# A change to a kernel

A Trainium2 kernel in Tile for eight cores. Each change is traced through the code before it is run; then its result is given, and at the end why.

## The inputs

From the reference program:

~~~python
kernel_name = 'mk_seq_preln_d1_jaxref_r4_332231'
_drawn_inputs = setup_float32
def setup_float32(seed: int=0):
    np.random.seed(seed)
    _w = jnp.asarray
    def _L0_attn_setup():
        import jax, jax.numpy as jnp
        import numpy as np
        B, S, QD = (2, 1024, 512)
        H, D = (32, 64)
        INNER = H * D
        key = jax.random.key(0)
        ks = jax.random.split(key, 6)
        scale = 1.0 / np.sqrt(QD)
        return {'hidden_states': jax.random.normal(ks[0], (B, S, QD), dtype=jnp.float32), 'Wq': jax.random.normal(ks[1], (QD, INNER), dtype=jnp.float32) * scale, 'Wk': jax.random.normal(ks[2], (QD, INNER), dtype=jnp.float32) * scale, 'Wv': jax.random.normal(ks[3], (QD, INNER), dtype=jnp.float32) * scale, 'Wo': jax.random.normal(ks[4], (INNER, QD), dtype=jnp.float32) * (1.0 / np.sqrt(INNER)), 'bo': jax.random.normal(ks[5], (QD,), dtype=jnp.float32) * 0.01}
    _L0_attn_in = _L0_attn_setup()
    def _L0_ffn_setup():
        import jax, jax.numpy as jnp
        import numpy as np
        E, TOP_K, D, H = (8, 2, 512, 352)
        B, S = (2, 512)
        key = jax.random.key(0)
        ks = jax.random.split(key, 8)
        x = jax.random.normal(ks[0], (B, S, D), dtype=jnp.float32)
        gate_w = jax.random.normal(ks[1], (E, D), dtype=jnp.float32) * (1.0 / np.sqrt(D))
        gate_b = jax.random.normal(ks[2], (E,), dtype=jnp.float32) * 0.01
        bias = jnp.zeros((E,), dtype=jnp.float32)
        w1 = jax.random.normal(ks[3], (E, H, D), dtype=jnp.float32) * (1.0 / np.sqrt(D))
        b1 = jax.random.normal(ks[4], (E, H), dtype=jnp.float32) * 0.01
        w2 = jax.random.normal(ks[5], (E, D, H), dtype=jnp.float32) * (1.0 / np.sqrt(H))
        b2 = jax.random.normal(ks[6], (E, D), dtype=jnp.float32) * 0.01
        return {'x': x, 'gate_w': gate_w, 'gate_b': gate_b, 'bias': bias, 'w1': w1, 'b1': b1, 'w2': w2, 'b2': b2}
    _L0_ffn_in = _L0_ffn_setup()
    _d = {'L0_attn_hidden_states': _L0_attn_in['hidden_states'], 'L0_attn_Wq': _L0_attn_in['Wq'], 'L0_attn_Wk': _L0_attn_in['Wk'], 'L0_attn_Wv': _L0_attn_in['Wv'], 'L0_attn_Wo': _L0_attn_in['Wo'], 'L0_attn_bo': _L0_attn_in['bo'], 'L0_ffn_gate_w': _L0_ffn_in['gate_w'], 'L0_ffn_gate_b': _L0_ffn_in['gate_b'], 'L0_ffn_bias': _L0_ffn_in['bias'], 'L0_ffn_w1': _L0_ffn_in['w1'], 'L0_ffn_b1': _L0_ffn_in['b1'], 'L0_ffn_w2': _L0_ffn_in['w2'], 'L0_ffn_b2': _L0_ffn_in['b2']}
    _x0 = _d['L0_attn_hidden_states']
    _d['L0_attn_hidden_states'] = jax.random.normal(jax.random.fold_in(jax.random.key(0), 1), (1, 2048, 512), dtype=_x0.dtype)
    del _x0
    return _d
def setup_float32(seed=0):
    import zlib
    import numpy as np
    out = dict(_drawn_inputs(seed))
    spreads = {'L0_ffn_bias': (0.0, 0.1)}
    factors = {'L0_ffn_b1': 8.0, 'L0_ffn_b2': 8.0}
    for name, (base, spread) in spreads.items():
        noise = np.random.default_rng([zlib.crc32(name.encode()), seed]).standard_normal(out[name].shape)
        drawn = base * np.exp(spread * noise) if base else spread * noise
        out[name] = jnp.asarray(drawn.astype(out[name].dtype))
    for name, factor in factors.items():
        out[name] = (out[name] * factor).astype(out[name].dtype)
    return out
def setup_inputs():
    return {k: jnp.asarray(v).astype(jnp.bfloat16) for k, v in setup_float32(0).items()}
~~~

## The kernel

This version passes the check below.

~~~python
from contextlib import ExitStack
from concourse import bass, mybir
from concourse.kernels.custom_comms.operand import get_peer_info
from concourse.libnrt import PhysicalAddress, logical_to_physical_core_id
F32 = mybir.dt.float32
BF16 = mybir.dt.bfloat16
U32 = mybir.dt.uint32
ALU = mybir.AluOpType
ACT = mybir.ActivationFunctionType
ENG = mybir.EngineType
CORES = ("core_a", "core_b", "hbm")
G = 2816
NT = 22
def first_of_chip(arm):
    rank = arm.logical % 8
    node = arm.node_id_4
    dst = PhysicalAddress.from_phys(logical_to_physical_core_id(arm.logical - rank, node), node)
    peer = get_peer_info(arm.pa, dst)
    mask, bits = 0, [b for b in range(16) if peer.peer_dma_mask >> b & 1][-8:]
    for b in bits:
        mask |= 1 << b
    assert len(bits) == 8
    return rank, dict(pid=peer.peer_pid, routing_id=peer.peer_routing_id, dma_engine_mask=mask)
def input_shard_spec():
    return {
        "L0_attn_hidden_states": (None, CORES, None),
        "L0_ffn_w1": (None, None, CORES),
        "L0_ffn_w2": (None, CORES, None),
    }
def kernel(tc, ins, outs):
    nc = tc.nc
    x_d = ins["L0_attn_hidden_states"]
    out_d = outs[0]
    def after(later, earlier, why):
        tc.add_manual_dep(later.ins, earlier.ins.name,
                          mybir.DependencyInfo(mybir.DependencyClass.Sync, mybir.DependencyReason.DATA), reason=why)
    def behind(later, earlier):
        tc.add_manual_dep(later.ins, earlier.ins.name,
                          mybir.DependencyInfo(mybir.DependencyClass.NoSync, mybir.DependencyReason.DATA),
                          reason="engine order")
    with ExitStack() as ctx:
        const = ctx.enter_context(tc.tile_pool(name="const", bufs=1))
        big = ctx.enter_context(tc.tile_pool(name="big", bufs=1))
        work = ctx.enter_context(tc.tile_pool(name="work", bufs=2))
        PS = bass.MemoryType.PSUM
        mm = ctx.enter_context(tc.tile_pool(name="mm", bufs=2, space=PS))
        nmp = ctx.enter_context(tc.tile_pool(name="nmp", bufs=2, space=PS))
        tpp = ctx.enter_context(tc.tile_pool(name="tpp", bufs=2, space=PS))
        dram = ctx.enter_context(tc.tile_pool(name="dram", bufs=1, space=bass.MemoryType.DRAM))
        ph1 = tc.alloc_tile_pool(name="ph1", bufs=1)
        kvr = big.tile([128, 1040], BF16, name="kvr")
        kvg = big.tile([128, 16, 65], BF16, name="kvg")
        w1a = big.tile([128, 4, G], BF16, name="w1a")
        w2a = big.tile([128, 8, NT, 64], BF16, name="w2a")
        og = [big.tile([128, 8, 256], BF16, name=f"og{i}") for i in range(4)]
        nc.scalar.preload_act_table_set("silu_and_others")
        warm = const.tile([128, 512], BF16, name="warm")
        warmed = nc.vector.memset(warm[:], 0.0)
        xs = [const.tile([128, 512], BF16, name=f"xs{t}") for t in range(2)]
        for t in range(2):
            nc.sync.dma_start(out=xs[t][:], in_=x_d[0, t * 128:(t + 1) * 128, :])
        w = {}
        def load_w(nm, key, c, pool):
            tl = pool.tile([128, 4, 512], BF16, name=f"{nm}{c}")
            w[nm, c] = tl
            return nc.sync.dma_start(
                out=tl[:], in_=ins[key][:, c * 512:(c + 1) * 512].rearrange("(k p) n -> p k n", p=128))
        w1s = big.tile([128, 11, 2, 64], BF16, name="w1s")
        w2s = big.tile([128, 4, 352], BF16, name="w2s")
        load_w("wk", "L0_attn_Wk", 0, ph1)
        load_w("wv", "L0_attn_Wv", 0, ph1)
        last = None
        gw = const.tile([8, 512], BF16, name="gw")
        b1r = const.tile([128, 128], BF16, name="b1r")
        b2s = const.tile([128, 512], BF16, name="b2s")
        behind(nc.vector.memset(b1r[:], 0.0), warmed)
        nc.vector.memset(b2s[:], 0.0)
        bob = const.tile([128, 512], BF16, name="bob")
        gb2 = const.tile([128, 2, 8], BF16, name="gb2")
        for c in range(1, 4):
            load_w("wk", "L0_attn_Wk", c, ph1)
            if c == 1:
                for a in range(2):
                    nc.sync.dma_start(out=w2s[64 * a:64 * a + 64, :, :],
                                      in_=ins["L0_ffn_w2"][4 * a:4 * a + 4].rearrange("e d h -> d e h"))
            if c == 2:
                for a in range(2):
                    nc.sync.dma_start(
                        out=w1s[:, :, a, :],
                        in_=ins["L0_ffn_w1"][4 * a:4 * a + 4].rearrange("e h d -> (e h) d").rearrange(
                            "(j p) d -> p j d", p=128))
            load_w("wv", "L0_attn_Wv", c, ph1)
            if c == 3:
                nc.sync.dma_start(out=gw[:], in_=ins["L0_ffn_gate_w"][:, :])
                nc.sync.dma_start(out=b1r[0:NT, :], in_=ins["L0_ffn_b1"][:, :].flatten().rearrange("(t p) -> t p", p=128))
                nc.sync.dma_start(out=bob[:], in_=ins["L0_attn_bo"][None, :].to_broadcast([128, 512]))
                nc.sync.dma_start(out=b2s[0:8, :], in_=ins["L0_ffn_b2"][:, :])
                nc.sync.dma_start(out=gb2[:, 0, :], in_=ins["L0_ffn_gate_b"][None, :].to_broadcast([128, 8]))
                nc.sync.dma_start(out=gb2[:, 1, :], in_=ins["L0_ffn_bias"][None, :].to_broadcast([128, 8]))
        for c in range(4):
            last = load_w("wq", "L0_attn_Wq", c, big)
        ident = const.tile([128, 128], BF16, name="ident")
        nc.gpsimd.memset(ident[:], 1.0)
        nc.gpsimd.affine_select(out=ident[:], in_=ident[:], pattern=[[1, 128]], base=0, channel_multiplier=-1,
                                compare_op=ALU.is_equal, fill=0.0)
        neghalf = const.tile([128, 1], F32, name="neghalf")
        nc.gpsimd.memset(neghalf[:], -0.5)
        half = const.tile([128, 1], F32, name="half")
        nc.gpsimd.memset(half[:], 0.5)
        def ln_stats(src):
            st = work.tile([128, 6], F32, name="st")
            mv = work.tile([128, 2], F32, name="mv")
            rs = work.tile([128, 2], F32, name="rs")
            nc.vector.bn_stats(out=st[:], in_=src)
            nc.vector.bn_aggr(out=mv[:], in_=st[:])
            nc.vector.tensor_scalar_add(rs[:, 1:2], mv[:, 1:2], 1e-5)
            nc.gpsimd.tensor_tensor(rs[:, 0:1], rs[:, 1:2], neghalf[:], ALU.pow)
            return mv, rs
        xnT = big.tile([128, 4, 256], BF16, name="xnT")
        xn = []
        rs1 = [const.tile([128, 1], F32, name=f"rs1{t}") for t in range(2)]
        clamp = [const.tile([128, 1], F32, name=f"clamp{t}") for t in range(2)]
        for t in range(2):
            st = work.tile([128, 6], F32, name="st")
            mv = work.tile([128, 2], F32, name="mv")
            first = nc.vector.bn_stats(out=st[:], in_=xs[t][:])
            if t == 1:
                behind(first, centered)
            nc.vector.bn_aggr(out=mv[:], in_=st[:])
            xn.append(work.tile([128, 512], BF16, name="xn"))
            centered = nc.vector.tensor_scalar_sub(xn[t][:], xs[t][:], mv[:, 0:1])
            v = work.tile([128, 1], F32, name="v")
            nc.vector.tensor_scalar_add(v[:], mv[:, 1:2], 1e-5)
            nc.gpsimd.tensor_tensor(rs1[t][:], v[:], neghalf[:], ALU.pow)
            nc.gpsimd.tensor_tensor(clamp[t][:], v[:], half[:], ALU.pow)
            nc.gpsimd.tensor_scalar_mul(clamp[t][:], clamp[t][:], 1e-6)
        K = [ph1.tile([128, 2048], BF16, name=f"K{t}") for t in range(2)]
        V = [ph1.tile([128, 16, 130], BF16, name=f"V{t}") for t in range(2)]
        for t in range(2):
            nc.gpsimd.memset(V[t][:].rearrange("p a (h e) -> p (a h) e", h=2)[:, :, 64:65], 1.0)
        sched = tc.manual_schedule(engines={ENG.PE})
        ctx.enter_context(sched)
        cc = ctx.enter_context(tc.collective(
            replica_groups=[list(range(8))],
            shared_outs=[kvr[:], kvg[:], w1a[:], w2a[:], *[o[:] for o in og]], sems=8))
        s_a2a, s_ag, s_w1, s_w2, *s_o = cc.sems
        ps = mm.tile([128, 512], F32, name="ps")
        for i in range(7):
            nc.tensor.matmul(ps[:], lhsT=warm[:, 0:128], rhs=warm[:], start=True, stop=True)
        def x_tr(t):
            tp = tpp.tile([128, 4, 128], BF16, name="tp")
            for k in range(4):
                nc.tensor.transpose(tp[:, k, :], xn[t][:, k * 128:(k + 1) * 128], ident[:])
            tok = slice(t * 128, t * 128 + 128)
            nc.scalar.copy(out=xnT[:, 0:2, tok], in_=tp[:, 0:2, :])
            if t == 0:
                nc.scalar.copy(out=xnT[:, 2:4, tok], in_=tp[:, 2:4, :])
            else:
                nc.vector.tensor_copy(out=xnT[:, 2:4, tok], in_=tp[:, 2:4, :])
        x_tr(0)
        pay = big.tile([128, 16, 65], BF16, name="pay")
        def proj_k(c):
            for t in range(2):
                ps = mm.tile([128, 512], F32, name="ps")
                for k in range(4):
                    if c == t == 0 and k == 2:
                        x_tr(1)
                    nc.tensor.matmul(ps[:], lhsT=xnT[:, k, t * 128:(t + 1) * 128], rhs=w["wk", c][:, k, :],
                                     start=k == 0, stop=k == 3)
                nc.scalar.activation(out=K[t][:, c * 512:(c + 1) * 512], in_=ps[:], func=ACT.Relu,
                                     scale=rs1[t][:, 0:1])
        def proj_v(c):
            for t in range(2):
                ps = mm.tile([128, 512], F32, name="ps")
                for k in range(4):
                    nc.tensor.matmul(ps[:], lhsT=xnT[:, k, t * 128:(t + 1) * 128], rhs=w["wv", c][:, k, :],
                                     start=k == 0, stop=k == 3)
                nc.vector.tensor_scalar_mul(
                    V[t][:].rearrange("p a (h e) -> p (a h) e", h=2)[:, 8 * c:8 * c + 8, 0:64],
                    ps[:].rearrange("p (a e) -> p a e", a=8), rs1[t][:, 0:1])
        def kvpairs(g):
            ps = nmp.tile([128, 2, 512], F32, name="nm")
            for c in range(2):
                for i in range(4):
                    p = 8 * g + 4 * c + i
                    for t in range(2):
                        for h in range(2):
                            nc.tensor.matmul(ps[64 * h:64 * h + 64, c, 65 * i:65 * i + 65],
                                             lhsT=K[t][:, p * 128 + 64 * h:p * 128 + 64 * h + 64],
                                             rhs=V[t][:, p, 65 * h:65 * h + 65], start=t == 0, stop=t == 1,
                                             tile_position=(0, 64 * h))
            nc.vector.tensor_copy(out=pay[:, 8 * g:8 * g + 8, :].rearrange("p (c a) e -> p c (a e)", c=2),
                                  in_=ps[:, :, 0:260])
        w2t = big.tile([128, NT, 64], BF16, name="w2t")
        w2sf = w2s[:].rearrange("p e h -> p (e h)")
        w1t = big.tile([128, 11, 128], BF16, name="w1t")
        HALVES = ((0, 6), (6, 11))
        def w2_tr(b):
            lo, hi = HALVES[b]
            tp = tpp.tile([128, 6, 128], BF16, name="tp")
            for j in range(lo, hi):
                nc.tensor.transpose(tp[:, j - lo, :], w2sf[:, j * 128:(j + 1) * 128], ident[:])
            nc.scalar.copy(out=w2t[:].rearrange("p (a j) d -> p j a d", a=2)[:, lo:hi, :, :],
                           in_=tp[:, 0:hi - lo, :].rearrange("p j (a d) -> p j a d", a=2))
        def w1_tr(b):
            lo, hi = HALVES[b]
            tp = tpp.tile([128, 6, 128], BF16, name="tp")
            for j in range(lo, hi):
                nc.tensor.transpose(tp[:, j - lo, :], w1s[:, j, :, :].rearrange("p a d -> p (a d)"), ident[:])
            nc.vector.tensor_copy(out=w1t[:, lo:hi, :], in_=tp[:, 0:hi - lo, :])
        proj_k(0)
        proj_v(0)
        proj_k(1)
        proj_v(1)
        w2_tr(0)
        proj_k(2)
        kvpairs(0)
        proj_v(2)
        w2_tr(1)
        proj_k(3)
        proj_v(3)
        n1 = 0
        def send_w1(kk, dep=None):
            a, k = divmod(kk, 4)
            n = cc.remote_dma_broadcast_einops(
                w1a[:, k, a * 1408:a * 1408 + 1408],
                w1t[16 * kk:16 * kk + 16, :, :].rearrange("p j c -> p (j c)"), remote_sem=s_w1,
                repeat="R p c -> S (R p) c")
            if dep is not None:
                after(cc.last_trigger, dep, "behind the loads")
            return n
        selsum = const.tile([128, 16], BF16, name="selsum")
        sel32 = const.tile([128, 16], F32, name="sel32")
        nc.vector.reduce_sum(out=sel32[:], in_=ident[:].rearrange("a (r p) -> a p r", p=16), axis=mybir.AxisListType.X)
        nc.vector.tensor_copy(out=selsum[:], in_=sel32[:])
        iota8 = const.tile([128, 8], F32, name="iota8")
        nc.gpsimd.iota(iota8[:], pattern=[[1, 8]], base=0, channel_multiplier=0, allow_small_or_imprecise_dtypes=True)
        xb = [const.tile([128, 512], F32, name=f"xb{t}") for t in range(2)]
        for t in range(2):
            nc.gpsimd.tensor_add(xb[t][:], xs[t][:], bob[:])
        gb = const.tile([128, 8], F32, name="gb")
        nc.gpsimd.tensor_add(gb[:], gb2[:, 0, :], gb2[:, 1, :])
        gwp = const.tile([128, 4, 8, 16], BF16, name="gwp")
        nc.gpsimd.memset(gwp[:], 0.0)
        nc.gpsimd.tensor_copy(out=gwp[0:8], in_=gw[:].rearrange("e (r k q) -> e k r q", r=8, k=4))
        cT = [const.tile([128, 128], BF16, name=f"cT{t}") for t in range(2)]
        cbl = [const.tile([128, 128], BF16, name=f"cbl{t}") for t in range(2)]
        for t in range(2):
            nc.gpsimd.memset(cbl[t][:], 0.0)
        gwT = const.tile([128, 4, 8], BF16, name="gwT")
        b1T = const.tile([128, NT], F32, name="b1T")
        def small_tr():
            tp = tpp.tile([128, 4 * 8 + NT], F32, name="tp")
            for k in range(4):
                nc.tensor.matmul(tp[:, 8 * k:8 * k + 8], lhsT=gwp[:, k, :, :].rearrange("e r q -> e (r q)"),
                                 rhs=ident[:, 0:8], start=True, stop=True)
            nc.tensor.matmul(tp[:, 32:32 + NT], lhsT=b1r[:], rhs=ident[:, 0:NT], start=True, stop=True)
            nc.vector.tensor_copy(out=gwT[:].rearrange("p a b -> p (a b)"), in_=tp[:, 0:32])
            nc.vector.tensor_copy(out=b1T[:], in_=tp[:, 32:32 + NT])
        qT = big.tile([128, 16, 256], BF16, name="qT")
        def qproj(j):
            ps = mm.tile([128, 2, 256], F32, name="ps")
            for i in range(2):
                p = 2 * j + i
                for k in range(4):
                    nc.tensor.matmul(ps[:, i, :], lhsT=w["wq", p // 4][:, k, (p % 4) * 128:(p % 4 + 1) * 128],
                                     rhs=xnT[:, k, :], start=k == 0, stop=k == 3)
            nc.scalar.activation(out=qT[:, 2 * j:2 * j + 2, :], in_=ps[:], func=ACT.Relu)
        qproj(0)
        kvpairs(1)
        ph1.release()
        ph2 = ctx.enter_context(tc.tile_pool(name="ph2", bufs=1, reuse_waits="tile"))
        wo = []
        for c in range(4):
            wo.append(big.tile([128, 4, 512], BF16, name=f"wo{c}"))
        def load_wo(c, dep=None):
            d = nc.sync.dma_start(
                out=wo[c][:],
                in_=ins["L0_attn_Wo"][c * 512:(c + 1) * 512, :].rearrange("(k p) n -> p k n", p=128))
            if dep is not None:
                after(d, dep, "behind the exchange")
            return d
        load_wo(0)
        n = cc.remote_dma_broadcast_einops(kvr[:], pay[:].rearrange("p a e -> p (a e)"), remote_sem=s_a2a,
                                           rearrange="R (S p) c -> S (R p) c")
        cc.wait_inc(s_a2a, n, acquire=[kvr[:]])
        w1_tr(0)
        qproj(1)
        w1_tr(1)
        qproj(2)
        small_tr()
        n1 = send_w1(0)
        kv16 = big.tile([16, 1040], BF16, name="kv16")
        ps = nmp.tile([128, 2, 512], F32, name="nm")
        ps2 = mm.tile([128, 512], F32, name="ps")
        for i, (lo, n) in enumerate(((0, 512), (512, 512), (1024, 16))):
            o = ps[0:16, i, 0:n] if i < 2 else ps2[0:16, 0:n]
            nc.tensor.matmul(o, lhsT=selsum[:], rhs=kvr[:, lo:lo + n], start=True, stop=True)
        nc.scalar.copy(out=kv16[:, 0:512], in_=ps[0:16, 0, :])
        nc.vector.tensor_copy(out=kv16[:, 512:1024], in_=ps[0:16, 1, :])
        nc.vector.tensor_copy(out=kv16[:, 1024:1040], in_=ps2[0:16, 0:16])
        n = cc.remote_dma_broadcast_einops(kvg[:].rearrange("p a e -> p (a e)"), kv16[:], remote_sem=s_ag,
                                           repeat="R p c -> S (R p) c")
        x2t = cc.last_trigger
        cc.wait_inc(s_ag, n, acquire=[kvg[:]])
        for c in range(1, 4):
            d = load_wo(c, x2t)
        for kk in range(1, 3):
            n1 += send_w1(kk)
        for kk in range(3, 8):
            n1 += send_w1(kk, d)
        cc.wait_inc(s_w1, n1, acquire=[w1a[:]])
        n2 = cc.remote_dma_broadcast_einops(
            w2a[:].rearrange("p r a b -> p r (a b)"), w2t[:].rearrange("p a b -> p (a b)"), remote_sem=s_w2,
            repeat="R p c -> S p R c")
        cc.wait_inc(s_w2, n2, acquire=[w2a[:]])
        qproj(3)
        qproj(4)
        qproj(5)
        aT = [ph2.tile([128, 16, 128], BF16, name=f"aT{t}") for t in range(2)]
        aN = [ph2.tile([128, 16, 2, 64], BF16, name=f"aN{t}") for t in range(2)]
        def attn(t, p0, n):
            ps = nmp.tile([128, 2, 512], F32, name="nm")
            for i in range(n):
                for h in range(2):
                    nc.tensor.matmul(ps[:, h, 65 * i:65 * i + 65],
                                     lhsT=qT[64 * h:64 * h + 64, p0 + i, t * 128:(t + 1) * 128],
                                     rhs=kvg[64 * h:64 * h + 64, p0 + i, :], start=True, stop=True,
                                     tile_position=(64 * h, 0))
            pv = ps[:, :, 0:65 * n].rearrange("p h (a e) -> p h a e", e=65)
            rc = work.tile([128, 2, 6], F32, name="rc")
            nc.vector.tensor_scalar_max(rc[:, :, 0:n], pv[:, :, :, 64], clamp[t][:, 0:1])
            nc.vector.reciprocal(rc[:, :, 0:n], rc[:, :, 0:n])
            nc.vector.tensor_mul(aN[t][:, p0:p0 + n, :, :].rearrange("p a h e -> p h a e"), pv[:, :, :, 0:64],
                                 rc[:, :, 0:n].unsqueeze(3).to_broadcast([128, 2, n, 64]))
        def attn_tr(t, b):
            tp = tpp.tile([128, 8, 128], BF16, name="tp")
            for i in range(8):
                nc.tensor.transpose(tp[:, i, :], aN[t][:, b * 8 + i, :, :].rearrange("p h e -> p (h e)"), ident[:])
            for i, j in ((0, 2), (2, 4), (4, 8)):
                nc.scalar.copy(out=aT[t][:, b * 8 + i:b * 8 + j, :], in_=tp[:, i:j, :])
        x2 = [ph2.tile([128, 512], F32, name=f"x2{t}") for t in range(2)]
        xT = ph2.tile([128, 4, 2, 128], BF16, name="xT")
        xTl = ph2.tile([128, 4, 2, 128], BF16, name="xTl")
        cb = [ph2.tile([128, 8, 128], BF16, name=f"cb{t}") for t in range(2)]
        hs = ph2.tile([128, NT, 2, 128], BF16, name="hs")
        hw = ph2.tile([128, NT, 2, 128], BF16, name="hw")
        acc = {}
        def wo_mm(t, lo, hi):
            if lo == 0:
                acc[t] = mm.tile([128, 512], F32, name="ps")
            for p in range(lo, hi):
                nc.tensor.matmul(acc[t][:], lhsT=aT[t][:, p, :], rhs=wo[p // 4][:, p % 4, :],
                                 start=p == 0, stop=p == 15)
        hilo = {}
        def ln2(t):
            nc.vector.tensor_add(x2[t][:], acc[t][:], xb[t][:])
            mv, rs = ln_stats(x2[t][:])
            hi = work.tile([128, 4, 8, 16], BF16, name="hi")
            lo = work.tile([128, 4, 8, 16], BF16, name="lo")
            perm = "p (r k q) -> p k r q"
            nc.vector.tensor_scalar(out=hi[:], in0=x2[t][:].rearrange(perm, r=8, k=4), scalar1=mv[:, 0:1],
                                    scalar2=rs[:, 0:1], op0=ALU.subtract, op1=ALU.mult)
            x32 = work.tile([128, 512], F32, name="x32")
            nc.vector.tensor_scalar(out=x32[:], in0=x2[t][:], scalar1=mv[:, 0:1], scalar2=rs[:, 0:1],
                                    op0=ALU.subtract, op1=ALU.mult)
            nc.vector.tensor_sub(lo[:], x32[:].rearrange(perm, r=8, k=4), hi[:])
            hilo[t] = hi, lo
        def ln2_tr(t, which):
            src, dst = hilo[t][which], (xT, xTl)[which]
            tp = tpp.tile([128, 4, 128], BF16, name="tp")
            for k in range(4):
                nc.tensor.transpose(tp[:, k, :], src[:, k, :, :].rearrange("p r q -> p (r q)"), ident[:])
            if t == 0 and which == 0:
                nc.scalar.copy(out=dst[:, :, t, :], in_=tp[:])
            else:
                nc.vector.tensor_copy(out=dst[:, :, t, :], in_=tp[:])
        def score(t):
            sps = tpp.tile([128, 8], F32, name="tp")
            n = 0
            for src in (xT, xTl):
                for k in range(4):
                    nc.tensor.matmul(sps[:], lhsT=src[:, k, t, :], rhs=gwT[:, k, :], start=n == 0, stop=n == 7)
                    n += 1
            sc = work.tile([128, 8], F32, name="sc")
            nc.vector.tensor_add(sc[:], sps[:], gb[:])
            m8 = work.tile([128, 8], F32, name="m8")
            ix = work.tile([128, 8], U32, name="ix")
            ixf = work.tile([128, 2], F32, name="ixf")
            nc.vector.max(out=m8[:], in_=sc[:])
            df = work.tile([128, 1], F32, name="df")
            nc.vector.tensor_sub(df[:], m8[:, 0:1], m8[:, 1:2])
            nc.vector.max_index(out=ix[:], in_max=m8[:], in_values=sc[:])
            nc.vector.tensor_copy(out=ixf[:], in_=ix[:, 0:2])
            th = work.tile([128, 1], F32, name="th")
            nc.scalar.activation(out=th[:], in_=df[:], func=ACT.Tanh, scale=0.5)
            pp = work.tile([128, 2], F32, name="pp")
            nc.vector.tensor_scalar(out=pp[:, 0:1], in0=th[:], scalar1=0.5, scalar2=0.5, op0=ALU.mult, op1=ALU.add)
            nc.vector.tensor_scalar(out=pp[:, 1:2], in0=th[:], scalar1=-0.5, scalar2=0.5, op0=ALU.mult, op1=ALU.add)
            c1 = work.tile([128, 8], F32, name="c1")
            c2 = work.tile([128, 8], F32, name="c2")
            nc.vector.tensor_scalar(out=c1[:], in0=iota8[:], scalar1=ixf[:, 0:1], scalar2=pp[:, 0:1],
                                    op0=ALU.is_equal, op1=ALU.mult)
            nc.vector.tensor_scalar(out=c2[:], in0=iota8[:], scalar1=ixf[:, 1:2], scalar2=pp[:, 1:2],
                                    op0=ALU.is_equal, op1=ALU.mult)
            nc.vector.tensor_add(cbl[t][:, 0:8], c1[:], c2[:])
        def comb_t(t):
            tp = tpp.tile([128, 128], BF16, name="tp")
            nc.tensor.transpose(tp[:], cbl[t][:], ident[:])
            nc.vector.tensor_copy(out=cT[t][:], in_=tp[:])
            cd = dram.tile([8, 128], BF16, name=f"cd{t}")
            nc.sync.dma_start(out=cd[:], in_=cT[t][0:8, :])
            nc.sync.dma_start(out=cb[t][:].rearrange("p e c -> p (e c)"),
                              in_=cd[:].rearrange("e c -> (e c)")[None, :].to_broadcast([128, 1024]))
        def s1(t, b):
            lo, hi = 4 * b, min(NT, 4 * b + 4)
            if b % 3 == 2:
                ps = nmp.tile([128, 4, 128], F32, name="nm")
            else:
                ps = mm.tile([128, 4, 128], F32, name="ps")
            for tt in range(lo, hi):
                for k in range(4):
                    nc.tensor.matmul(ps[:, tt - lo, :], lhsT=w1a[:, k, tt * 128:(tt + 1) * 128], rhs=xT[:, k, t, :],
                                     start=k == 0, stop=k == 3)
            for tt in range(lo, hi):
                nc.scalar.activation(out=hs[:, tt, t, :], in_=ps[:, tt - lo, :], func=ACT.Silu,
                                     bias=b1T[:, tt:tt + 1])
        def weigh(t):
            for tt in range(NT):
                e0, e1 = (tt * 128) // 352, (tt * 128 + 127) // 352
                nc.vector.tensor_mul(hw[:, tt, t, :], hs[:, tt, t, :], cb[t][:, e1, :])
                if e0 != e1:
                    a = e1 * 352 - tt * 128
                    nc.vector.tensor_mul(hw[0:a, tt, t, :], hs[0:a, tt, t, :], cb[t][0:a, e0, :])
        def s2(t, r0, r1):
            n = r1 - r0
            ps = nmp.tile([128, 2, 512], F32, name="nm")
            o = ps[:, 0, 0:64 * n]
            nc.tensor.matmul(o, lhsT=cT[t][:], rhs=b2s[:, 64 * r0:64 * r1], start=True, stop=False)
            for tt in range(NT):
                nc.tensor.matmul(o.rearrange("p (r d) -> p r d", r=n), lhsT=hw[:, tt, t, :],
                                 rhs=w2a[:, r0:r1, tt, :], start=False, stop=tt == NT - 1)
                out = og[2 * t + r0 // 4][:, 0, 64 * (r0 % 4):64 * (r0 % 4) + 64 * n]
            nc.vector.tensor_add(out, o, x2[t][:, 64 * r0:64 * r1])
            emit(t, r0, r1)
        def emit(t, r0, r1):
            i, c0 = 2 * t + r0 // 4, 64 * (r0 % 4)
            c1 = c0 + 64 * (r1 - r0)
            for arm in tc.SwitchCoreId([ENG.Pool, ENG.SP], n=256):
                rank, route = first_of_chip(arm)
                if rank:
                    cc.remote_dma(og[i][:, rank, c0:c1], og[i][:, 0, c0:c1], remote_sem=s_o[i], **route)
                elif r1 % 4 == 0:
                    cc.wait_inc(s_o[i], 112 if r0 % 4 else 56, acquire=[og[i][:]])
                    o0 = 256 * (r0 // 4)
                    nc.sync.dma_start(
                        out=out_d[0, :, o0:o0 + 256].rearrange("(r t p) d -> t p r d", r=8, t=2)[t], in_=og[i][:])
        attn(0, 0, 6)
        qproj(6)
        attn(0, 6, 6)
        qproj(7)
        attn_tr(0, 0)
        attn(0, 12, 4)
        attn(1, 0, 6)
        wo_mm(0, 0, 4)
        attn_tr(0, 1)
        wo_mm(0, 4, 8)
        attn(1, 6, 6)
        wo_mm(0, 8, 12)
        attn(1, 12, 4)
        attn_tr(1, 0)
        wo_mm(0, 12, 16)
        ln2(0)
        attn_tr(1, 1)
        wo_mm(1, 0, 10)
        ln2_tr(0, 0)
        wo_mm(1, 10, 15)
        ln2_tr(0, 1)
        wo_mm(1, 15, 16)
        s1(0, 0)
        score(0)
        ln2(1)
        s1(0, 1)
        s1(0, 2)
        s1(0, 3)
        comb_t(0)
        ln2_tr(1, 0)
        s1(0, 4)
        s1(0, 5)
        ln2_tr(1, 1)
        s1(1, 0)
        score(1)
        weigh(0)
        s1(1, 1)
        s1(1, 2)
        s1(1, 3)
        comb_t(1)
        s1(1, 4)
        s1(1, 5)
        s2(0, 0, 4)
        s2(0, 4, 8)
        weigh(1)
        s2(1, 0, 4)
        s2(1, 4, 6)
        s2(1, 6, 8)
~~~

## The check

Each version is built for the chip and then run in the instruction-level simulator with its race detector on. The run must end, and the outputs must be finite and agree with the reference within bounds. A version can fail by a data race, a semaphore race, a deadlock, NaN or inf, wrong values, a read of memory that it has not written, or a refusal by the build. The simulator fills memory that was never written with NaN and refuses most reads of bytes that still belong to an earlier tile. Tile gives a tile its slot at its first write; tiles of one tag take their slots in the order in which the code first writes them, while other ready work may be reordered; a deadlock over slots is found when the kernel is built. The race detector takes semaphore waits and drains, with what follows from them, as order. Queue order serves between TensorE's matmuls and transposes, except in the row-tile case below; on another engine it does not order a compute instruction's write after an earlier compute instruction's read, whatever the distance. It also counts as data races, when nothing orders them, two engines on one PSUM bank and 32-partition quadrant, reads included; two matmuls from different row tiles of one tiling mode into one bank and quadrant; and two Pool instructions in which different Q7 cores both read or both write the same 16 partitions, the cores being counted from each operand's start partition. A wait on an engine's compute instruction covers its earlier compute instructions. Most reads of SBUF or PSUM bytes last written under another tensor's name are refused, padding included.

## Change 1, to the kernel above

~~~diff
--- before.py
+++ after.py
@@ -24,6 +24,7 @@
 def input_shard_spec():
     return {
         "L0_attn_hidden_states": (None, CORES, None),
+        "L0_attn_Wo": (CORES, None),
         "L0_ffn_w1": (None, None, CORES),
         "L0_ffn_w2": (None, CORES, None),
     }
@@ -48,8 +49,9 @@
         tpp = ctx.enter_context(tc.tile_pool(name="tpp", bufs=2, space=PS))
         dram = ctx.enter_context(tc.tile_pool(name="dram", bufs=1, space=bass.MemoryType.DRAM))
         ph1 = tc.alloc_tile_pool(name="ph1", bufs=1)
-        kvr = big.tile([128, 1040], BF16, name="kvr")
-        kvg = big.tile([128, 16, 65], BF16, name="kvg")
+        kvr = big.tile([128, 8, 128], BF16, name="kvr")
+        ksr = big.tile([128, 8, 16], F32, name="ksr")
+        ma = [big.tile([128, 8, 512], BF16, name=f"ma{a}") for a in range(2)]
         w1a = big.tile([128, 4, G], BF16, name="w1a")
         w2a = big.tile([128, 8, NT, 64], BF16, name="w2a")
         og = [big.tile([128, 8, 256], BF16, name=f"og{i}") for i in range(4)]
@@ -98,7 +100,9 @@
                 nc.sync.dma_start(out=gb2[:, 0, :], in_=ins["L0_ffn_gate_b"][None, :].to_broadcast([128, 8]))
                 nc.sync.dma_start(out=gb2[:, 1, :], in_=ins["L0_ffn_bias"][None, :].to_broadcast([128, 8]))
         for c in range(4):
-            last = load_w("wq", "L0_attn_Wq", c, big)
+            load_w("wq", "L0_attn_Wq", c, big)
+        wos = big.tile([128, 2, 512], BF16, name="wos")
+        nc.sync.dma_start(out=wos[:], in_=ins["L0_attn_Wo"].rearrange("(a p) n -> p a n", a=2))
         ident = const.tile([128, 128], BF16, name="ident")
         nc.gpsimd.memset(ident[:], 1.0)
         nc.gpsimd.affine_select(out=ident[:], in_=ident[:], pattern=[[1, 128]], base=0, channel_multiplier=-1,
@@ -135,15 +139,15 @@
             nc.gpsimd.tensor_tensor(clamp[t][:], v[:], half[:], ALU.pow)
             nc.gpsimd.tensor_scalar_mul(clamp[t][:], clamp[t][:], 1e-6)
         K = [ph1.tile([128, 2048], BF16, name=f"K{t}") for t in range(2)]
-        V = [ph1.tile([128, 16, 130], BF16, name=f"V{t}") for t in range(2)]
-        for t in range(2):
-            nc.gpsimd.memset(V[t][:].rearrange("p a (h e) -> p (a h) e", h=2)[:, :, 64:65], 1.0)
+        V = [ph1.tile([128, 2048], BF16, name=f"V{t}") for t in range(2)]
+        ones = const.tile([128, 1], BF16, name="ones")
+        nc.gpsimd.memset(ones[:], 1.0)
         sched = tc.manual_schedule(engines={ENG.PE})
         ctx.enter_context(sched)
         cc = ctx.enter_context(tc.collective(
             replica_groups=[list(range(8))],
-            shared_outs=[kvr[:], kvg[:], w1a[:], w2a[:], *[o[:] for o in og]], sems=8))
-        s_a2a, s_ag, s_w1, s_w2, *s_o = cc.sems
+            shared_outs=[kvr[:], ksr[:], ma[0][:], ma[1][:], w1a[:], w2a[:], *[o[:] for o in og]], sems=9))
+        s_x1, s_m0, s_m1, s_w1, s_w2, *s_o = cc.sems
         ps = mm.tile([128, 512], F32, name="ps")
         for i in range(7):
             nc.tensor.matmul(ps[:], lhsT=warm[:, 0:128], rhs=warm[:], start=True, stop=True)
@@ -158,7 +162,8 @@
             else:
                 nc.vector.tensor_copy(out=xnT[:, 2:4, tok], in_=tp[:, 2:4, :])
         x_tr(0)
-        pay = big.tile([128, 16, 65], BF16, name="pay")
+        pay = big.tile([128, 16, 64], BF16, name="pay")
+        kss = big.tile([128, 16], F32, name="kss")
         def proj_k(c):
             for t in range(2):
                 ps = mm.tile([128, 512], F32, name="ps")
@@ -175,22 +180,23 @@
                 for k in range(4):
                     nc.tensor.matmul(ps[:], lhsT=xnT[:, k, t * 128:(t + 1) * 128], rhs=w["wv", c][:, k, :],
                                      start=k == 0, stop=k == 3)
-                nc.vector.tensor_scalar_mul(
-                    V[t][:].rearrange("p a (h e) -> p (a h) e", h=2)[:, 8 * c:8 * c + 8, 0:64],
-                    ps[:].rearrange("p (a e) -> p a e", a=8), rs1[t][:, 0:1])
+                nc.vector.tensor_scalar_mul(V[t][:, c * 512:(c + 1) * 512], ps[:], rs1[t][:, 0:1])
         def kvpairs(g):
             ps = nmp.tile([128, 2, 512], F32, name="nm")
-            for c in range(2):
-                for i in range(4):
-                    p = 8 * g + 4 * c + i
-                    for t in range(2):
-                        for h in range(2):
-                            nc.tensor.matmul(ps[64 * h:64 * h + 64, c, 65 * i:65 * i + 65],
-                                             lhsT=K[t][:, p * 128 + 64 * h:p * 128 + 64 * h + 64],
-                                             rhs=V[t][:, p, 65 * h:65 * h + 65], start=t == 0, stop=t == 1,
-                                             tile_position=(0, 64 * h))
-            nc.vector.tensor_copy(out=pay[:, 8 * g:8 * g + 8, :].rearrange("p (c a) e -> p c (a e)", c=2),
-                                  in_=ps[:, :, 0:260])
+            for i in range(8):
+                p = 8 * g + i
+                for t in range(2):
+                    for h in range(2):
+                        cols = slice(p * 128 + 64 * h, p * 128 + 64 * h + 64)
+                        nc.tensor.matmul(ps[64 * h:64 * h + 64, 0, 64 * i:64 * i + 64], lhsT=V[t][:, cols],
+                                         rhs=K[t][:, cols], start=t == 0, stop=t == 1, tile_position=(0, 64 * h))
+            for i in range(8):
+                p = 8 * g + i
+                for t in range(2):
+                    nc.tensor.matmul(ps[:, 1, i:i + 1], lhsT=K[t][:, p * 128:p * 128 + 128], rhs=ones[:],
+                                     start=t == 0, stop=t == 1)
+            nc.vector.tensor_copy(out=pay[:, 8 * g:8 * g + 8, :], in_=ps[:, 0, :].rearrange("p (a d) -> p a d", a=8))
+            nc.scalar.copy(out=kss[:, 8 * g:8 * g + 8], in_=ps[:, 1, 0:8])
         w2t = big.tile([128, NT, 64], BF16, name="w2t")
         w2sf = w2s[:].rearrange("p e h -> p (e h)")
         w1t = big.tile([128, 11, 128], BF16, name="w1t")
@@ -229,10 +235,20 @@
             if dep is not None:
                 after(cc.last_trigger, dep, "behind the loads")
             return n
-        selsum = const.tile([128, 16], BF16, name="selsum")
-        sel32 = const.tile([128, 16], F32, name="sel32")
-        nc.vector.reduce_sum(out=sel32[:], in_=ident[:].rearrange("a (r p) -> a p r", p=16), axis=mybir.AxisListType.X)
-        nc.vector.tensor_copy(out=selsum[:], in_=sel32[:])
+        bd = const.tile([128, 2, 128], BF16, name="bd")
+        nc.gpsimd.memset(bd[:], 0.0)
+        kbd = const.tile([128, 16, 2], BF16, name="kbd")
+        nc.gpsimd.memset(kbd[:], 0.0)
+        GROUPS = ((0, 0, 8), (1, 0, 4), (1, 4, 8))
+        rch = [const.tile([128, 2, 128], BF16, name=f"rch{g}") for g in range(3)]
+        rcT = [const.tile([128, 256], BF16, name=f"rcT{g}") for g in range(3)]
+        for g in range(3):
+            nc.gpsimd.memset(rch[g][:], 0.0)
+        sel = const.tile([128, 16, 2, 64], BF16, name="sel")
+        nc.gpsimd.memset(sel[:], 0.0)
+        for base in (0, 32):
+            nc.gpsimd.affine_select(out=sel[:], in_=sel[:], pattern=[[2, 16], [1, 2], [0, 64]], base=base,
+                                    channel_multiplier=-1, compare_op=ALU.not_equal, fill=1.0)
         iota8 = const.tile([128, 8], F32, name="iota8")
         nc.gpsimd.iota(iota8[:], pattern=[[1, 8]], base=0, channel_multiplier=0, allow_small_or_imprecise_dtypes=True)
         xb = [const.tile([128, 512], F32, name=f"xb{t}") for t in range(2)]
@@ -257,88 +273,86 @@
             nc.tensor.matmul(tp[:, 32:32 + NT], lhsT=b1r[:], rhs=ident[:, 0:NT], start=True, stop=True)
             nc.vector.tensor_copy(out=gwT[:].rearrange("p a b -> p (a b)"), in_=tp[:, 0:32])
             nc.vector.tensor_copy(out=b1T[:], in_=tp[:, 32:32 + NT])
-        qT = big.tile([128, 16, 256], BF16, name="qT")
-        def qproj(j):
+        qT = big.tile([128, 2, 8, 256], BF16, name="qT")
+        qn = big.tile([128, 2, 8, 256], BF16, name="qn")
+        def qproj(a, j):
             ps = mm.tile([128, 2, 256], F32, name="ps")
             for i in range(2):
-                p = 2 * j + i
+                p = 2 * (2 * j + i) + a
                 for k in range(4):
                     nc.tensor.matmul(ps[:, i, :], lhsT=w["wq", p // 4][:, k, (p % 4) * 128:(p % 4 + 1) * 128],
                                      rhs=xnT[:, k, :], start=k == 0, stop=k == 3)
-            nc.scalar.activation(out=qT[:, 2 * j:2 * j + 2, :], in_=ps[:], func=ACT.Relu)
-        qproj(0)
+            nc.scalar.activation(out=qT[:, a, 2 * j:2 * j + 2, :], in_=ps[:], func=ACT.Relu)
+        def den(g):
+            a, lo, hi = GROUPS[g]
+            m, s0 = 2 * (hi - lo), 2 * (8 * a + lo)
+            dn = tpp.tile([128, 2, 16], F32, name="tp")
+            for t in range(2):
+                for i in range(lo, hi):
+                    nc.tensor.matmul(dn[:, t, 2 * (i - lo):2 * (i - lo) + 2],
+                                     lhsT=qT[:, a, i, t * 128:(t + 1) * 128], rhs=kbd[:, 2 * i + a, :],
+                                     start=True, stop=True)
+            rc = work.tile([128, 2, 16], F32, name="rc")
+            for t in range(2):
+                nc.vector.tensor_scalar_max(rc[:, t, 0:m], dn[:, t, 0:m], clamp[t][:, 0:1])
+            nc.vector.reciprocal(rc[:, :, 0:m], rc[:, :, 0:m])
+            nc.vector.tensor_copy(out=rch[g][:, :, s0:s0 + m], in_=rc[:, :, 0:m])
+            nc.vector.tensor_sub(rch[g][:, :, 32 + s0:32 + s0 + m], rc[:, :, 0:m], rch[g][:, :, s0:s0 + m])
+        def den_tr(g):
+            tp = tpp.tile([128, 2, 128], BF16, name="tp")
+            for t in range(2):
+                nc.tensor.transpose(tp[:, t, :], rch[g][:, t, :], ident[:])
+            nc.scalar.copy(out=rcT[g][:], in_=tp[:].rearrange("p t c -> p (t c)"))
+        def scale_q(g, chunks):
+            a = GROUPS[g][0]
+            ps = nmp.tile([128, 2, 4, 128], F32, name="nm")
+            for b, (t, i0) in enumerate(chunks):
+                for i in range(4):
+                    nc.tensor.matmul(ps[:, b, i, :], lhsT=sel[:, 8 * a + i0 + i, :, :].rearrange("p h c -> p (h c)"),
+                                     rhs=rcT[g][:, t * 128:(t + 1) * 128], start=True, stop=True)
+            for b, (t, i0) in enumerate(chunks):
+                tok = slice(t * 128, t * 128 + 128)
+                nc.vector.tensor_mul(qn[:, a, i0:i0 + 4, tok], qT[:, a, i0:i0 + 4, tok], ps[:, b, :, :])
+        qproj(0, 0)
         kvpairs(1)
         ph1.release()
         ph2 = ctx.enter_context(tc.tile_pool(name="ph2", bufs=1, reuse_waits="tile"))
-        wo = []
-        for c in range(4):
-            wo.append(big.tile([128, 4, 512], BF16, name=f"wo{c}"))
-        def load_wo(c, dep=None):
-            d = nc.sync.dma_start(
-                out=wo[c][:],
-                in_=ins["L0_attn_Wo"][c * 512:(c + 1) * 512, :].rearrange("(k p) n -> p k n", p=128))
-            if dep is not None:
-                after(d, dep, "behind the exchange")
-            return d
-        load_wo(0)
-        n = cc.remote_dma_broadcast_einops(kvr[:], pay[:].rearrange("p a e -> p (a e)"), remote_sem=s_a2a,
-                                           rearrange="R (S p) c -> S (R p) c")
-        cc.wait_inc(s_a2a, n, acquire=[kvr[:]])
+        n = cc.remote_dma_broadcast_einops(kvr[:], pay[:].rearrange("p (s a) d -> p s (a d)", a=2), remote_sem=s_x1,
+                                           rearrange="R P S F -> S P R F")
+        n += cc.remote_dma_broadcast_einops(ksr[:], kss[:], remote_sem=s_x1, repeat="R p c -> S p R c")
+        cc.wait_inc(s_x1, n, acquire=[kvr[:], ksr[:]])
         w1_tr(0)
-        qproj(1)
+        qproj(0, 1)
         w1_tr(1)
-        qproj(2)
-        small_tr()
+        qproj(0, 2)
+        red = tpp.tile([128, 128], F32, name="tp")
+        for r in range(8):
+            nc.tensor.matmul(red[:], lhsT=ident[:], rhs=kvr[:, r, :], start=r == 0, stop=r == 7)
+        redv = red[:].rearrange("p (a d) -> p a d", a=2)
+        nc.vector.tensor_copy(out=bd[0:64, :, 0:64], in_=redv[0:64])
+        nc.scalar.copy(out=bd[64:128, :, 64:128], in_=redv[64:128])
+        kst = const.tile([128, 16], F32, name="kst")
+        nc.vector.reduce_sum(out=kst[:], in_=ksr[:].rearrange("p r c -> p c r"), axis=mybir.AxisListType.X)
+        for h in range(2):
+            nc.vector.tensor_copy(out=kbd[64 * h:64 * h + 64, :, h], in_=kst[64 * h:64 * h + 64, :])
         n1 = send_w1(0)
-        kv16 = big.tile([16, 1040], BF16, name="kv16")
+        n1 += send_w1(1)
+        qproj(0, 3)
         ps = nmp.tile([128, 2, 512], F32, name="nm")
-        ps2 = mm.tile([128, 512], F32, name="ps")
-        for i, (lo, n) in enumerate(((0, 512), (512, 512), (1024, 16))):
-            o = ps[0:16, i, 0:n] if i < 2 else ps2[0:16, 0:n]
-            nc.tensor.matmul(o, lhsT=selsum[:], rhs=kvr[:, lo:lo + n], start=True, stop=True)
-        nc.scalar.copy(out=kv16[:, 0:512], in_=ps[0:16, 0, :])
-        nc.vector.tensor_copy(out=kv16[:, 512:1024], in_=ps[0:16, 1, :])
-        nc.vector.tensor_copy(out=kv16[:, 1024:1040], in_=ps2[0:16, 0:16])
-        n = cc.remote_dma_broadcast_einops(kvg[:].rearrange("p a e -> p (a e)"), kv16[:], remote_sem=s_ag,
-                                           repeat="R p c -> S (R p) c")
-        x2t = cc.last_trigger
-        cc.wait_inc(s_ag, n, acquire=[kvg[:]])
-        for c in range(1, 4):
-            d = load_wo(c, x2t)
-        for kk in range(1, 3):
+        m16 = [const.tile([128, 512], BF16, name=f"m16{a}") for a in range(2)]
+        for a in range(2):
+            nc.tensor.matmul(ps[:, a, :], lhsT=bd[:, a, :], rhs=wos[:, a, :], start=True, stop=True)
+            (nc.vector.tensor_copy if a else nc.scalar.copy)(out=m16[a][:], in_=ps[:, a, :])
+        for a, sem in enumerate((s_m0, s_m1)):
+            n = cc.remote_dma_broadcast_einops(ma[a][:], m16[a][:], remote_sem=sem, repeat="R p c -> S p R c")
+            cc.wait_inc(sem, n, acquire=[ma[a][:]])
+        for kk in range(2, 8):
             n1 += send_w1(kk)
-        for kk in range(3, 8):
-            n1 += send_w1(kk, d)
         cc.wait_inc(s_w1, n1, acquire=[w1a[:]])
         n2 = cc.remote_dma_broadcast_einops(
             w2a[:].rearrange("p r a b -> p r (a b)"), w2t[:].rearrange("p a b -> p (a b)"), remote_sem=s_w2,
             repeat="R p c -> S p R c")
         cc.wait_inc(s_w2, n2, acquire=[w2a[:]])
-        qproj(3)
-        qproj(4)
-        qproj(5)
-        aT = [ph2.tile([128, 16, 128], BF16, name=f"aT{t}") for t in range(2)]
-        aN = [ph2.tile([128, 16, 2, 64], BF16, name=f"aN{t}") for t in range(2)]
-        def attn(t, p0, n):
-            ps = nmp.tile([128, 2, 512], F32, name="nm")
-            for i in range(n):
-                for h in range(2):
-                    nc.tensor.matmul(ps[:, h, 65 * i:65 * i + 65],
-                                     lhsT=qT[64 * h:64 * h + 64, p0 + i, t * 128:(t + 1) * 128],
-                                     rhs=kvg[64 * h:64 * h + 64, p0 + i, :], start=True, stop=True,
-                                     tile_position=(64 * h, 0))
-            pv = ps[:, :, 0:65 * n].rearrange("p h (a e) -> p h a e", e=65)
-            rc = work.tile([128, 2, 6], F32, name="rc")
-            nc.vector.tensor_scalar_max(rc[:, :, 0:n], pv[:, :, :, 64], clamp[t][:, 0:1])
-            nc.vector.reciprocal(rc[:, :, 0:n], rc[:, :, 0:n])
-            nc.vector.tensor_mul(aN[t][:, p0:p0 + n, :, :].rearrange("p a h e -> p h a e"), pv[:, :, :, 0:64],
-                                 rc[:, :, 0:n].unsqueeze(3).to_broadcast([128, 2, n, 64]))
-        def attn_tr(t, b):
-            tp = tpp.tile([128, 8, 128], BF16, name="tp")
-            for i in range(8):
-                nc.tensor.transpose(tp[:, i, :], aN[t][:, b * 8 + i, :, :].rearrange("p h e -> p (h e)"), ident[:])
-            for i, j in ((0, 2), (2, 4), (4, 8)):
-                nc.scalar.copy(out=aT[t][:, b * 8 + i:b * 8 + j, :], in_=tp[:, i:j, :])
         x2 = [ph2.tile([128, 512], F32, name=f"x2{t}") for t in range(2)]
         xT = ph2.tile([128, 4, 2, 128], BF16, name="xT")
         xTl = ph2.tile([128, 4, 2, 128], BF16, name="xTl")
@@ -346,12 +360,15 @@
         hs = ph2.tile([128, NT, 2, 128], BF16, name="hs")
         hw = ph2.tile([128, NT, 2, 128], BF16, name="hw")
         acc = {}
-        def wo_mm(t, lo, hi):
-            if lo == 0:
+        done = [0, 0]
+        def wo_mm(t, *items):
+            if t not in acc:
                 acc[t] = mm.tile([128, 512], F32, name="ps")
-            for p in range(lo, hi):
-                nc.tensor.matmul(acc[t][:], lhsT=aT[t][:, p, :], rhs=wo[p // 4][:, p % 4, :],
-                                 start=p == 0, stop=p == 15)
+            for a, lo, hi in items:
+                for i in range(lo, hi):
+                    done[t] += 1
+                    nc.tensor.matmul(acc[t][:], lhsT=qn[:, a, i, t * 128:(t + 1) * 128], rhs=ma[a][:, i, :],
+                                     start=done[t] == 1, stop=done[t] == 16)
         hilo = {}
         def ln2(t):
             nc.vector.tensor_add(x2[t][:], acc[t][:], xb[t][:])
@@ -455,46 +472,51 @@
                     o0 = 256 * (r0 // 4)
                     nc.sync.dma_start(
                         out=out_d[0, :, o0:o0 + 256].rearrange("(r t p) d -> t p r d", r=8, t=2)[t], in_=og[i][:])
-        attn(0, 0, 6)
-        qproj(6)
-        attn(0, 6, 6)
-        qproj(7)
-        attn_tr(0, 0)
-        attn(0, 12, 4)
-        attn(1, 0, 6)
-        wo_mm(0, 0, 4)
-        attn_tr(0, 1)
-        wo_mm(0, 4, 8)
-        attn(1, 6, 6)
-        wo_mm(0, 8, 12)
-        attn(1, 12, 4)
-        attn_tr(1, 0)
-        wo_mm(0, 12, 16)
+        qproj(1, 0)
+        den(0)
+        qproj(1, 1)
+        den_tr(0)
+        small_tr()
+        qproj(1, 2)
+        den(1)
+        scale_q(0, ((0, 0), (0, 4)))
+        scale_q(0, ((1, 0), (1, 4)))
+        qproj(1, 3)
+        den_tr(1)
+        wo_mm(0, (0, 0, 2))
+        den(2)
+        wo_mm(0, (0, 2, 4))
+        scale_q(1, ((0, 0), (1, 0)))
+        wo_mm(0, (0, 4, 8))
+        den_tr(2)
+        wo_mm(0, (1, 0, 4))
+        scale_q(2, ((0, 4), (1, 4)))
+        wo_mm(1, (0, 0, 2))
+        wo_mm(0, (1, 4, 8))
         ln2(0)
-        attn_tr(1, 1)
-        wo_mm(1, 0, 10)
+        wo_mm(1, (0, 2, 8), (1, 0, 4))
         ln2_tr(0, 0)
-        wo_mm(1, 10, 15)
+        wo_mm(1, (1, 4, 7))
         ln2_tr(0, 1)
-        wo_mm(1, 15, 16)
+        wo_mm(1, (1, 7, 8))
         s1(0, 0)
         score(0)
         ln2(1)
         s1(0, 1)
         s1(0, 2)
         s1(0, 3)
-        comb_t(0)
         ln2_tr(1, 0)
         s1(0, 4)
+        comb_t(0)
+        ln2_tr(1, 1)
         s1(0, 5)
-        ln2_tr(1, 1)
+        score(1)
         s1(1, 0)
-        score(1)
-        weigh(0)
         s1(1, 1)
         s1(1, 2)
+        comb_t(1)
+        weigh(0)
         s1(1, 3)
-        comb_t(1)
         s1(1, 4)
         s1(1, 5)
         s2(0, 0, 4)
~~~

### Trace

1. Hunks in order.
 - `L0_attn_Wo` is sharded by rows, 256 per core.
 - `kvr` becomes [128,8,128]. `ksr` (F32) and `ma[0..1]` are new and `kvg` goes.
 - `wos` [128,2,512] replaces the `wo` loads.
 - `V` loses its ones column and `ones` is added. `sems=9`.
 - `pay` becomes [128,16,64] and `kss` is new. `kvpairs` swaps its operands and adds key sums in bank 1.
 - `selsum` goes. `bd`, `kbd`, `rch`, `rcT` and `sel` arrive in `const`.
 - `qT` is regrouped by pair parity and `qn` is added. `den`, `den_tr` and `scale_q` use tags `tp`, `rc` and `nm`.
 - The exchange becomes: reduce into `red`, multiply into `m16`, gather into `ma`.
 - `aT`, `aN` and `attn` go. `wo_mm` reads `qn` and `ma`. `comb_t`, `weigh` and `score` move.

2. Do the new shard and exchange agree? Core S has Wo rows 256S..256S+255, which are pairs 2S and 2S+1, and `wos[:, a]` is pair 2S+a. `pay[:].rearrange("p (s a) d -> p s (a d)", a=2)` sends destination S the same two pairs, 128 columns, into `kvr[:, R, :]`. `ma[a][:, r, :]` is therefore pair 2r+a. `p = 2 * (2 * j + i) + a` stores pair 2i'+a at `qT[:, a, i']`. The indices match at i'=0, 3 and 7.

3. Is the algebra kept? `lhsT=V`, `rhs=K` leaves (KV)^T with v on partitions. `bd` puts head 0 at rows and columns 0..63 and head 1 at 64..127. With `lhsT=bd[:, a, :]` the product is KV times Wo by key dimension, which is what `qn` (query dimension on partitions) contracts. `kst` sums eight F32 ranks; `kbd[64h.., :, h]` gives one denominator per head. The clamp is unchanged and q stays without the LN scale, so the ratio holds. Bf16 rounding of `bd`, `m16` and `qn` is of the order of the former rounding of `kv16` and `aN`.

4. PSUM in `kvpairs`. Bank 0 holds 8×64 = 512 fp32. For each i, two `start` matmuls touch quadrants 0-1 and 2-3, then the t=1 pair closes them, before the next i clears bits. The Trainium skill's PSUM page says `first_mm` clears bits of a bank × quadrants and not data, so finished sums survive. Bank 1 columns 0..7 run the same way. DVE reads bank 0 and ACT bank 1, both fully written where read. `red` is split by DVE on quadrants 0-1 and ACT on 2-3, so no quadrant is shared.

5. Denominators. Group 0: m=16, s0=0; group 1: m=8, s0=16; group 2: m=8, s0=24. High parts go to columns s0.., low parts to 32+s0... `sel` gets 1 where partition = 2x+y and 2x+y+32, with x=8a+i. The unused rows of `rch` are zero from its memset, so no NaN enters the product. `scale_q(2, ((0,4),(1,4)))` uses i=4..7, the range of group 2. `scale_q` fills 2×4×128 fp32, exactly two banks; the multiply has one PSUM input. These operands are legal.

6. Is `qn` or `qT` read too early? `den(1)` follows `qproj(1,1)` (i 0..3) and `den(2)` follows `qproj(1,3)` (i 4..7). `wo_mm(0, (1,4,8))` follows `scale_q(2, ...)`. Each `wo_mm` total is 16: t=0 has 2+2+4+4+4, t=1 has 2+6+4+3+1. Start and stop fall on counts 1 and 16.

7. Can slots lock? `mm` has two: `acc[0]` opens after `qproj(1,3)`, `acc[1]` after `scale_q(2, ...)`, and nothing else asks `mm` until `s1(0,0)`, after `ln2(0)` has read `acc[0]`. `s1(0,1)` follows `ln2(1)`. Tags `tp` and `nm` are evacuated by DVE or ACT without later PE work. No cycle appears.

8. Semaphores: five names plus four `s_o` make nine. `s_x1` takes two transfers and is waited for with the sum, once. `s_m0` and `s_m1` have one transfer each. The lost `after(d, dep)` edges only delayed loads; no data passed through them. `small_tr` still precedes `s1` and `score`. `comb_t(0)` precedes `weigh(0)`.

9. Does SBUF hold it? Per partition, `big`: kvr 2048, ksr 512, ma 16384, w1a 22528, w2a 22528, og 16384, wq 16384, w1s 2816, w2s 2816, wos 2048, xnT 2048, pay 2048, kss 64, w2t 2816, w1t 2816, qT 8192, qn 8192. Sum 130624.

10. `const`, padded to 32 bytes: the names from `warm` to `clamp` 6880; ones 32, bd 512, kbd 64, rch 1536, rcT 1536, sel 4096 bring 14656; iota8 32, xb 4096, gb 32, gwp 1024, cT 512, cbl 512, gwT 64, b1T 96, kst 64, m16 2048. Sum 23136.

11. `work`, two slots: 13 small tiles 416, xn 1024, rc 128, hi 1024, lo 1024, x32 2048; 5664 each, 11328. `ph1`: eight weights 32768, K 8192, V 8192; 49152. `ph2` (34816) lies where `ph1` was and is smaller.

12. Total 130624+23136+11328+49152 = 214240. The skill's SBUF page gives 224 KiB less 16 KiB of descriptor scratch, about 208 KiB or 212992 bytes. The excess is 1248 bytes; dropping all padding saves under 700, so about 213650 still exceeds it. The same sum before the change: big 124032, const 13344, work 11264, and `ph2` 51200 in place of `ph1` 49280, making 199840, which fits.

13. Could tiles first written after `ph1.release()` take the freed space? `m16`, `kst` and most of `work` are such tiles, and counting them late would bring the peak under the limit. They belong to `const` and `work`, opened before `ph1` and closed after it, and a tag's slot is sized over all its tiles. The printed lines do not show whether a pool's space is laid out as a whole; that is the one doubt.

14. Weighing. Dataflow, banks, slots and semaphores close. The only place that does not close is space: the pools open together with `ph1` sum above the usable partition, driven by `ma`, `qn`, `sel`, `rch`, `rcT` and `m16`. If pools are laid out whole, the build should refuse for lack of SBUF before anything runs; otherwise a pass is likely.

Verdict before the run: the build refuses it (chance of passing: 40 in 100).

### Result

The version was refused by the build.

~~~text
ValueError: Not enough space for pool "ph1" with 48 kb per partition, max_allocated=0 in MemoryType.SB. There was 46.625 kb per partition left
Pool allocated at kernel.py:63
~~~

## Trying a fix

Step 12 found this. `ph1` asks for 48 kb and 46.625 kb is left, so 1408 bytes are missing, against 1248 in the trace. A repair must free them: `qn`, 8192 bytes, is first written after `ph1.release()`, so it can live in `ph2`.

~~~diff
--- before.py
+++ after.py
@@ -275,5 +275,4 @@
             nc.vector.tensor_copy(out=b1T[:], in_=tp[:, 32:32 + NT])
         qT = big.tile([128, 2, 8, 256], BF16, name="qT")
-        qn = big.tile([128, 2, 8, 256], BF16, name="qn")
         def qproj(a, j):
             ps = mm.tile([128, 2, 256], F32, name="ps")
@@ -318,4 +317,5 @@
         ph1.release()
         ph2 = ctx.enter_context(tc.tile_pool(name="ph2", bufs=1, reuse_waits="tile"))
+        qn = ph2.tile([128, 2, 8, 256], BF16, name="qn")
         n = cc.remote_dma_broadcast_einops(kvr[:], pay[:].rearrange("p (s a) d -> p s (a d)", a=2), remote_sem=s_x1,
                                            rearrange="R P S F -> S P R F")
~~~

Before `ph1` 54.625 kb should be left, enough for its 48 kb. `ph2` grows from 34816 to 43008 bytes, still below 49152. The first write of `qn` waits for the last matmuls on the old weights, which stand earlier in the PE order, so no cycle forms. No peer writes `qn`. The remaining risk is a fault that the refused build hid, in the new exchange or the rounding. Chance of passing: 82 in 100.

The patched version passed the check.

The run confirms that 8192 bytes moved out of the permanent part make room for `ph1`, and that no hidden fault stopped the check; the patched version was not run on a chip. The patch cures the fault and keeps the whole change. It gives up only a place of its own for `qn`, whose first write now has to wait for the last use of the `ph1` tiles on its bytes.

## Why change 1 failed

A pool must fit whole beside the pools that are open. That follows from the message together with the count; the usable size comes from the Trainium skill's SBUF page. Before the change `big`, `const` and `work` took 124032, 13344 and 11200 bytes, which left about 64,250 of about 212,800 for the larger phase pool, `ph2` with 51200. The change adds 16512 bytes to those three, while `ph2` shrinks to 34816.

On a chip. The build refuses this version, so no program exists and nothing reaches a chip.

The trace in hindsight. Steps 9 to 12 decided it, by the true cause. Step 12 has a false addend and so a false sum, "11264" and "199840", for the kernel before the change: its `rc` is [128, 2, 6] F32, 48 bytes padded to 64, so `work` was 11200 and the sum is 199776, which still fits. Step 5 speaks of unused "rows" of `rch` where its unused columns are meant; they become rows only in `rcT`, and the conclusion holds. The failing sum, 214240, recounts as stated; the message implies 160 bytes more, which no printed tile accounts for. The doubt of step 13 is settled: tiles of `const` and `work` first written after `ph1.release()` still count while `ph1` is placed, so pools are laid out whole. The dataflow, bank, slot and semaphore findings of steps 2 to 8 are borne out by the patched version, which moves only the allocation of `qn`.

To carry over. When a change adds tiles to pools that stay open beside two successive phase pools, add up bytes per partition for each phase with every pool at its full size, and check whether a tile first written after the first phase's release sits in a permanent pool.
